# A change to a kernel

A Trainium2 kernel in raw Bass. Each change is traced through the code before it is run; then its result is given, and at the end why.

## The inputs

From the reference program:

~~~python
kernel_name = 'mk_adj_seq_d1_adj_r2_2829be'
_drawn_inputs = setup_inputs
def setup_inputs(seed: int=0):
    np.random.seed(seed)
    _w = jnp.asarray
    def _rec_inputs():
        import jax
        import jax.numpy as jnp
        _gk = jax.random.key(seed)
        x = 7.22e-05 + 1 * jax.random.normal(jax.random.fold_in(_gk, 1), (8, 1024, 256), jnp.float32)
        _a = jax.random.bernoulli(jax.random.fold_in(_gk, 2), 0.00390625, (8, 1024, 1024))
        adj = _a.astype(jnp.int32)
        return (x, adj)
    x, adj = _rec_inputs()
    def _L0_gnn_setup():
        import jax, jax.numpy as jnp
        import numpy as np
        B, N, E, FF, L = (8, 1024, 256, 128, 2)
        LN_EPS = 1e-05
        SCALE = float(np.sqrt(FF))
        def layer_norm(x, g, b):
            m = jnp.mean(x, axis=-1, keepdims=True)
            v = jnp.mean(jnp.square(x - m), axis=-1, keepdims=True)
            return (x - m) * jax.lax.rsqrt(v + LN_EPS) * g + b
        key = jax.random.key(seed)
        ks = jax.random.split(key, 9)
        s = 0.02
        node_fts = jax.random.normal(ks[0], (B, N, E), jnp.float32)
        rel_edges = jax.random.randint(ks[1], (B, N, N), 0, 2, jnp.int32)
        Wq = jax.random.normal(ks[2], (L, FF, E), jnp.float32) * s
        bq = jnp.zeros((L, FF), jnp.float32)
        Wk = jax.random.normal(ks[3], (L, FF, E), jnp.float32) * s
        bk = jnp.zeros((L, FF), jnp.float32)
        Wc = jax.random.normal(ks[4], (L, E, E), jnp.float32) * s
        ln_g = jnp.ones((L, E), jnp.float32)
        ln_b = jnp.zeros((L, E), jnp.float32)
        return {'node_fts': node_fts, 'rel_edges': rel_edges, 'Wq': Wq, 'bq': bq, 'Wk': Wk, 'bk': bk, 'Wc': Wc, 'ln_g': ln_g, 'ln_b': ln_b}
    _L0_gnn_all = _L0_gnn_setup()
    _L0_gnn_in = {k: v for k, v in _L0_gnn_all.items() if k in ('Wq', 'bq', 'Wk', 'bk', 'Wc', 'ln_g', 'ln_b')}
    del _L0_gnn_all
    return {'x': x, 'adj': adj, 'L0_gnn_Wq': _L0_gnn_in['Wq'], 'L0_gnn_bq': _L0_gnn_in['bq'], 'L0_gnn_Wk': _L0_gnn_in['Wk'], 'L0_gnn_bk': _L0_gnn_in['bk'], 'L0_gnn_Wc': _L0_gnn_in['Wc'], 'L0_gnn_ln_g': _L0_gnn_in['ln_g'], 'L0_gnn_ln_b': _L0_gnn_in['ln_b']}
def setup_inputs(seed=0):
    import zlib
    import numpy as np
    out = dict(_drawn_inputs(seed))
    spreads = {'L0_gnn_bq': (0.0, 0.8),
     'L0_gnn_bk': (0.0, 0.8),
     'L0_gnn_ln_g': (1.0, 0.2),
     'L0_gnn_ln_b': (0.0, 0.1)}
    factors = {'L0_gnn_Wq': 2.953, 'L0_gnn_Wk': 2.811}
    for name, (base, spread) in spreads.items():
        noise = np.random.default_rng([zlib.crc32(name.encode()), seed]).standard_normal(out[name].shape)
        drawn = base * np.exp(spread * noise) if base else spread * noise
        out[name] = jnp.asarray(drawn.astype(out[name].dtype))
    for name, factor in factors.items():
        out[name] = (out[name] * factor).astype(out[name].dtype)
    return out
~~~

## The kernel

This version passes the check below. Parts that the changes do not touch are left out, as marked.

~~~python
import concourse.bass as bass
from concourse import mybir
from contextlib import ExitStack
def gnn_kernel(nc, x, adj, wq, bq, wk, bk, wc, ln_g, ln_b, out):
    fp32 = mybir.dt.float32
    fp32r = mybir.dt.float32r
    bf16 = mybir.dt.bfloat16
    fp16 = mybir.dt.float16
    int32 = mybir.dt.int32
    ALU = mybir.AluOpType
    ACT = mybir.ActivationFunctionType
    AX = mybir.AxisListType
    P = 128
    NG, N, D = x.shape
    L, F, _ = wq.shape
    TILES = N // P
    DT = D // P
    PAIRS = NG // 2
    HALF = N // 2
    BANK = 512
    STAGES = 2 * L
    STEPS = STAGES * TILES
    EPS = 1e-5
    PENALTY = -2.0 ** 64
    SCALE = float(F) ** 0.5
    NO_EDGE = -PENALTY / SCALE / 2
    SCHEDULE = [[("z", 2, 0), ("xT", 0, 1)], [("z", 3, 0), ("xT", 1, 1)], [("q", 0, 1)], [("k", 0, 1), ("xT", 2, 1)],
                [("z", 0, 1)], [("z", 1, 1), ("xT", 3, 1)], [("k", 1, 1)], [("q", 1, 1)]]
    AHEAD = [("wqk", 0), ("xT", 0), ("xT", 1), ("xT", 2), ("xT", 3), ("q", 0), ("k", 0), ("k", 1), ("wc", 0),
             ("q", 1)]
    FIRST_SCHEDULE = [[("z", 2, 0)], [("z", 3, 0)], [("peak", 1, 0)], [("xT", 0, 1), ("xT", 1, 1)],
                      [("xT", 2, 1), ("xT", 3, 1)], [("q", 0, 1), ("k", 0, 1)], [("z", 0, 1), ("z", 1, 1)],
                      [("k", 1, 1), ("q", 1, 1)]]
    PEAKS = {2: ("peak", 0, 0), 4: ("peak", 1, 0)}
    FIRST_Q = AHEAD.index(("q", 0))
    BEHIND = [("wqk", 1), ("wc", 1), ("z", 0), ("z", 1)]
    FIRST_GROUPS = len(AHEAD + BEHIND)
    WIDE = FIRST_GROUPS + len(FIRST_SCHEDULE[0])
    WARM_UP = 7
    ADJ_RING = 4
    FIRST_ADJ = 8
    RING = 4
    LAG = 3
    UP = 2.0 ** 15
    EXPONENT = 0x7F800000
    ONE_BIT = 2.0 ** 23
    LEAST_WEIGHT = 2.0 ** -20
    LEAST_REACH = 2.0 ** -12
    HALF_UP = 13
    PRODUCT = 2.0 ** -14
    LATE_NORMS = 4
    NORM_REACH = float(D) ** 0.5
# ... lines 53 to 56 left out
    with ctx:
        def sb(name, shape, dt=fp32):
            return ctx.enter_context(nc.sbuf_tensor(name, shape, dt))
        def pb(name, shape):
            return ctx.enter_context(nc.psum_tensor(name, shape, fp32))
        def sem(name):
            return ctx.enter_context(nc.semaphore(name))
        def split(name, shape):
            return sb(name + "_high", shape, fp16), sb(name + "_low", shape, fp16)
        ident = sb("ident", [P, P])
# ... lines 67 to 71 left out
        table_loaded = sb("table_loaded", [P, 1])
        wqk = [split(f"wqk{k}", [P, 2, DT * F]) for k in range(L)]
        wcT = [split(f"wcT{k}", [P, DT, D]) for k in range(L)]
        nodes = [sb(f"nodes{s}", [P, TILES, D]) for s in range(4)]
        penalty = [sb(f"penalty{s}", [P, TILES, N], bf16) for s in range(2)]
        adj_in = sb("adj_in", [P, ADJ_RING, N], int32)
        spare = [nodes[2 + h][:, :, :].rearrange("p t d -> p (t d)").bitcast(int32) for h in range(2)]
        adj_slot = [adj_in[:, r, :] for r in range(ADJ_RING)] + \
            [spare[h][:, N * i:N * (i + 1)] for h in range(2) for i in range(2)]
        xT = split("xT", [P, DT, N])
        q = [split(f"q{s}", [P, N]) for s in range(2)]
        k = [split(f"k{s}", [P, N]) for s in range(2)]
        z = [sb(f"z{s}", [P, TILES, 2, D], fp16) for s in range(2)]
        masked_scores = sb("masked_scores", [P, N])
        halves16 = [sb(f"halves16_{s}", [P, 2, N], fp16) for s in range(2)]
        landing = [sb(f"landing{s}", [P, N]) for s in range(RING)]
        halvesT = [landing[s][:, :].bitcast(fp16).rearrange("p (c o) -> p c o", o=P) for s in range(RING)]
        wqk_in = landing[0][:, :].rearrange("p (l m d) -> p l m d", l=L, m=2)
        wc_in = landing[1][:, :].rearrange("p (l a d) -> p l a d", l=L, a=DT)
        late_probs = adj_in[:, 0, :].bitcast(fp32)
        peaks = sb("peaks", [P, NG, TILES // 2])
        peak = sb("peak", [P, NG])
# ... lines 94 to 105 left out
        x_up = sb("x_up", [P, NG + 1])
# ... lines 107 to 136 left out
        constants = sem("constants")
        x_in = [[sem(f"x_in{s}{j}") for j in range(TILES // 2)] for s in range(4)]
        stored = [[sem(f"stored{s}{j}") for j in range(TILES // 2)] for s in range(4)]
        adj_arrived = [sem(f"adj_arrived{r}") for r in range(FIRST_ADJ)]
        penalties = sem("penalties")
        early_penalties = sem("early_penalties")
        proj_made = sem("proj_made")
        proj_high = sem("proj_high")
        proj_split = sem("proj_split")
        scores_made = sem("scores_made")
        masked = sem("masked")
        probs_made = sem("probs_made")
        highs16_made = sem("highs16_made")
        lows16_made = sem("lows16_made")
        transposed = [sem(f"transposed{r}") for r in range(RING)]
        peaks_made = sem("peaks_made")
        sums_made = sem("sums_made")
        peak_made = sem("peak_made")
        x_spread = sem("x_spread")
# ... lines 156 to 163 left out
        scale_step = sem("scale_step")
# ... lines 165 to 178 left out
        last_tiles_made = sem("last_tiles_made")
        nodes_made = sem("nodes_made")
        block = ctx.enter_context(nc.Block())
        def dest(kind, j, s, part):
            if kind == "wqk":
                return wqk[j][part][:, :, :]
            if kind == "wc":
                return wcT[j][part][:, :, :]
            if kind == "xT":
                return xT[part][:, :, 2 * P * j:2 * P * (j + 1)]
            if kind == "z":
                return z[s % 2][:, 2 * j:2 * j + 2, part, :]
            return {"q": q, "k": k}[kind][s % 2][part][:, HALF * j:HALF * (j + 1)]
        def node_set(p, s):
            return (p + s // STAGES) % 2 * 2 + s % 2
        def scale_of(p, s):
            return 2 * (p + s // STAGES) + s % 2 if s % STAGES < 2 else NG
        def scale_round(i):
            return {0: 0, 1: 1, NG: 2}.get(i, i // 2 + 2)
        def x_scaled_at(i):
            return 8 * scale_round(i) + 3
        def scaled_at(i):
            return 2 * scale_round(i) + 1
        def z_scaled_at(i):
            return 2 * scale_round(i) + 2
        FIRST_PEAK = TILES + 2
        def peaks_in(p, last, g):
            if p == 0 and g < 2:
                return [(1, 2 * g + i) for i in range(2)]
            i = g - FIRST_PEAK
            return [(2 * (p + 1) + i % 2, i // 2)] if 0 <= i < TILES and not last else []
        EARLY = TILES
        def make_penalty(engine, wait_ge, p, n, made):
            if n < 2 * TILES:
                r, loads = n % FIRST_ADJ, n // FIRST_ADJ + 1
            else:
                r, loads = n % ADJ_RING, 2 + 4 * p + (n - 2 * TILES) // ADJ_RING + 1
            wait_ge(adj_arrived[r], 16 * loads)
            engine.tensor_scalar(penalty[n // TILES % 2][:, n % TILES, :], adj_slot[r], 0.0, PENALTY,
                                 ALU.is_equal, ALU.mult).then_inc(made, 1)
        def bank(n):
            return (proj_ps + ctx_ps)[n % 4] if n < WIDE else proj_ps[n % 2]
        def bank_free(n):
            return n - 3 if n < WIDE else n - 1
        def bank_as(n, kind):
            ps = bank(n)[:, :]
            return ps if kind in ("q", "k") else ps.rearrange("p (a c) -> p a c", a=2)
        def scheduled(last, s, t):
            groups = FIRST_SCHEDULE[t] if s == 0 else SCHEDULE[t]
            groups = groups + ([PEAKS[t]] if s == 2 and t in PEAKS and not last else [])
            return [(kind, j, s + on) for kind, j, on in groups if not (last and s + on >= STAGES)]
        def stage_groups(last, s):
            return [group for t in range(TILES) for group in scheduled(last, s, t)]
        def groups_ahead(last, s):
            return FIRST_GROUPS + sum(len(stage_groups(last, r)) for r in range(s))
        def groups_of(last, g):
            s, t = g // TILES, g % TILES
            made = stage_groups(last, s)
            first = [(kind, j, 0, len(AHEAD) + i) for i, (kind, j) in enumerate(BEHIND)] if g == 0 else []
            return first + [(kind, j, on, groups_ahead(last, s) + made.index((kind, j, on)))
                            for kind, j, on in scheduled(last, s, t)]
        PAIR_GROUPS = sum(len(stage_groups(False, s)) for s in range(1, STAGES + 1))
        def highs_with(p, last, s, n):
            first = [(kind, j, 0) for kind, j in AHEAD + BEHIND]
            kinds = [kind for kind, _, _ in first + [group for r in range(STAGES + 1)
                                                     for group in stage_groups(last, r)]]
            return p * (PAIR_GROUPS - 2) + sum(kind != "peak" for kind in kinds[:n + 1])
        def graph_of(p, s, side):
            return 2 * (p + (s > 0)) + side
        def wholes_before(s, kind, j):
            order = [("q", 0), ("k", 0), ("k", 1), ("q", 1)]
            return 4 * s + order.index((kind, j))
        AHEAD_GROUPS = [(kind, j, 0, i) for i, (kind, j) in enumerate(AHEAD)]
        def split_with(last, kind, j, s):
            if s == 0 and (kind, j) in AHEAD + BEHIND:
                return (AHEAD + BEHIND).index((kind, j)) + 1
            made_in = s if (kind, j, s) in stage_groups(last, s) else s - 1
            return groups_ahead(last, made_in) + stage_groups(last, made_in).index((kind, j, s)) + 1
        FIRST = range(TILES)
        BODY = range(TILES, STEPS + TILES)
        LATE = STEPS - 1
        def tile_of(last, u):
            return {LATE - 1: LATE, LATE: LATE - 1}.get(u, u) if last else u
        def exists(p, last, u):
            return u >= 0 and not (last and u >= STEPS)
        def late_bank(h):
            return proj_ps[h][:, :].rearrange("p (c o) -> p c o", o=P)
        def late_part(part, h):
            first = TILES * part + TILES // 2 * h
            return halvesT[LATE % RING][:, first:first + TILES // 2, :]
        @block.sync
        def _(sp):
            def load_adj(graph, t, r):
                sp.dma_start(adj_slot[r], adj_v[graph, t]).then_inc(adj_arrived[r], 16)
            def load_x(p, side, j):
                into = node_set(p, side)
                sp.dma_start(nodes[into][:, 2 * j:2 * j + 2, :], x_v[2 * p + side, j]).then_inc(x_in[into][j], 16)
            def transpose(p, v):
                sp.wait_ge(lows16_made, p * STEPS + (v + 1))
                if p == 0 and v < L:
                    sp.wait_ge(proj_made, FIRST_GROUPS)
                if v >= RING:
                    sp.wait_ge(ctx_made, p * STEPS + (v - RING + 1))
                sp.dma_start_transpose(halvesT[v % RING],
                                       halves16[v % 2][:, :, :].rearrange("p a i -> p (a i)")
                                       ).then_inc(transposed[v % RING], 16)
            def step(p, last, g):
                s, t = g // TILES, g % TILES
                pair = [(side, (g - TILES * (2 + side) - 7) // 2) for side in range(2)
                        if (g - TILES * (2 + side) - 7) % 2 == 0
                        and 0 <= g - TILES * (2 + side) - 7 < TILES]
                for side, j in pair:
                    made = node_set(p, side)
                    if last and side == 1 and j == TILES // 2 - 1:
                        for i, a in enumerate((1, 0)):
                            sp.wait_ge(last_tiles_made, LATE_NORMS - 1 + i)
                            sp.dma_start(out_v[p * 2 + side, j][:, a, :],
                                         nodes[made][:, 2 * j + a, :]).then_inc(stored[made][j], 16)
                        continue
                    by_pool = TILES * (2 + side) + 2 * j + 2
                    if last and by_pool > STEPS - LATE_NORMS:
                        sp.wait_ge(last_tiles_made, by_pool - (STEPS - LATE_NORMS))
                        by_pool = STEPS - LATE_NORMS
                    sp.wait_ge(nodes_made, p * STEPS + by_pool)
                    sp.dma_start(out_v[p * 2 + side, j],
                                 nodes[made][:, 2 * j:2 * j + 2, :]).then_inc(stored[made][j], 16)
                if exists(p, last, g - 1) and not (last and g - 1 == LATE):
                    transpose(p, g - 1)
                if s == 4 and not last and t < ADJ_RING:
                    sp.wait_ge(penalties, p * 16 + (24 + t + 1 - EARLY))
                    load_adj(p * 2 + 3, ADJ_RING + t, t)
                if s == 1 and not last and t < ADJ_RING:
                    sp.wait_ge(penalties, p * 16 + (16 - EARLY))
                    sp.wait_ge(early_penalties, EARLY)
                    load_adj(p * 2 + 2, t, t)
                if s == 1 and not last and t < TILES // 2:
                    for side in range(2):
                        if p > 0:
                            sp.wait_ge(stored[node_set(p + 1, side)][t], 16 * ((p + 1) // 2))
                        load_x(p + 1, side, t)
                if s == 3 and not last:
                    sp.wait_ge(penalties, p * 16 + (16 + t + 1 - EARLY))
                    load_adj(p * 2 + (2 if t < ADJ_RING else 3), (ADJ_RING + t) % TILES, t % ADJ_RING)
            def load_wqk(layer):
                for m, w in enumerate((wq, wk)):
                    sp.dma_start(wqk_in[:, layer, m, :], w[layer]).then_inc(wqk_arrived[layer], 16)
            load_wqk(0)
            for j in range(TILES // 2):
                load_x(0, 0, j)
            for layer in range(L):
                sp.dma_start(wc_in[:, layer], wc[layer].rearrange("(a p) d -> p a d", p=P)).then_inc(wc_arrived, 16)
            for layer in range(1, L):
                load_wqk(layer)
# ... lines 332 to 337 left out
            for g in FIRST:
                for n in range(2 * g - 2, 2 * g):
                    if 0 <= n < FIRST_ADJ:
                        sp.wait_ge((early_penalties, penalties)[n % 2], n // 2 + 1)
                        load_adj(1, n, n)
                step(0, False, g)
# ... lines 344 to 404 left out
        def _(act):
            act.wait_ge(constants, 2)
            nc.scalar.activation(table_loaded[:, :], ident[:, 0:1], ACT.Exp)
            def projections(p, groups):
                for kind, j, s, n in groups:
                    if kind == "peak":
                        continue
                    act.wait_ge(proj_made, p * PAIR_GROUPS + (n + 1))
                    high, i = dest(kind, j, s, 0), scale_of(p, s)
                    if kind in ("q", "k"):
                        m, whole = ("q", "k").index(kind), p * STAGES * 4 + wholes_before(s, kind, j)
                        act.wait_ge(scaled, scaled_at(i))
                        nc.scalar.activation(bank_as(n, kind), bank_as(n, kind), ACT.Identity, scale=PRODUCT,
                                             bias=b_up[:, i, m:m + 1]).then_inc(whole_made, 1)
                        act.wait_ge(whole_made, whole + 1)
                        nc.scalar.activation(high, bank_as(n, kind), ACT.Identity).then_inc(proj_high, 1)
                    elif kind == "z":
                        nc.scalar.activation(high, bank_as(n, kind), ACT.Identity, scale=PRODUCT).then_inc(proj_high, 1)
                    elif kind == "xT":
                        act.wait_ge(scale_step, x_scaled_at(i))
                        nc.scalar.activation(high, bank_as(n, kind), ACT.Identity,
                                             scale=x_up[:, i:i + 1]).then_inc(proj_high, 1)
                    else:
                        c = j if kind == "wqk" else L + j
                        act.wait_ge(weight_step, 5 if c == 0 else 11)
                        nc.scalar.activation(high, bank_as(n, kind), ACT.Identity,
                                             scale=w_up[:, c:c + 1]).then_inc(proj_high, 1)
            def step(p, last, g):
                if p > 0 or g > 0:
                    projections(p, groups_of(last, g))
                if exists(p, last, g):
                    r = g % RING
                    act.wait_ge(masked, p * STEPS + (g + 1))
                    if p == 0 and g == 0:
                        act.wait_ge(tops_made, 1)
                        act.wait_ge(weight_step, 7)
                    late = last and g == LATE
                    if g > 0 and not late:
                        act.wait_ge(lows16_made, p * STEPS + g)
                    i = scale_of(p, g // TILES)
                    act.wait_ge(scaled, scaled_at(i))
                    nc.scalar.activation(exp_bias[:, r:r + 1], neg_max[:, r:r + 1], ACT.Identity,
                                         scale=exp_scale[:, i:i + 1]).then_inc(bias_ready, 1)
                    act.wait_ge(bias_ready, p * STEPS + (g + 1))
                    nc.scalar.activation(late_probs if late else probs_ps[:, :], masked_scores[:, :], ACT.Exp,
                                         bias=exp_bias[:, r:r + 1], scale=minus_scale[:, i:i + 1],
                                         accum_out=row_sum[:, r:r + 1]).then_inc(probs_made, 1)
                if p == 0 and g == 0:
                    projections(p, groups_of(last, g))
                if last and g == LATE:
                    act.wait_ge(ctx_made, p * STEPS + (g - RING + 1))
                    for h in range(2):
                        act.wait_ge(late_turned, h + 1)
                        nc.scalar.activation(late_part(0, h), late_bank(h), ACT.Identity,
                                             scale=UP).then_inc(late_highs, 1)
                elif exists(p, last, g):
                    act.wait_ge(probs_made, p * STEPS + (g + 1))
                    if g >= 2:
                        act.wait_ge(transposed[(g - 2) % RING], 16 * ((p * STEPS + g - 2) // RING + 1))
                    nc.scalar.activation(halves16[g % 2][:, 0, :], probs_ps[:, :], ACT.Identity,
                                         scale=UP).then_inc(highs16_made, 1)
            projections(0, AHEAD_GROUPS)
            for g in FIRST:
                step(0, False, g)
            for p in range(PAIRS):
                for g in BODY:
                    step(p, p == PAIRS - 1, g)
        @block.vector
        def _(dve):
            def projections(p, last, groups):
                for kind, j, s, n in groups:
                    if kind == "peak":
                        graph = graph_of(p, s, j)
                        dve.wait_ge(proj_made, p * PAIR_GROUPS + (n + 1))
                        nc.vector.tensor_reduce(out=bound[:, graph:graph + 1], in_=bank(n)[:, 0:P], axis=AX.X,
                                                op=ALU.max).then_inc(proj_split, 1)
                        if j == 1:
                            dve.wait_ge(proj_split, p * PAIR_GROUPS + (n + 1))
                            first = graph_of(p, s, 0) if s > 0 else graph
                            graph_scale(first, graph - first + 1)
                        continue
                    dve.wait_ge(proj_high, highs_with(p, last, s, n))
                    high, low = dest(kind, j, s, 0), dest(kind, j, s, 1)
                    if kind in ("q", "k"):
                        nc.vector.tensor_tensor(low, bank_as(n, kind), high, ALU.subtract).then_inc(proj_split, 1)
                        continue
                    if kind == "z":
                        up = PRODUCT
                    elif kind == "xT":
                        i = scale_of(p, s)
                        dve.wait_ge(scale_step, x_scaled_at(i))
                        up = x_up[:, i:i + 1]
                    else:
                        c = j if kind == "wqk" else L + j
                        dve.wait_ge(weight_step, 5 if c == 0 else 11)
                        up = w_up[:, c:c + 1]
                    nc.vector.scalar_tensor_tensor(out=low, in0=bank_as(n, kind), scalar=up, in1=high,
                                                   op0=ALU.mult, op1=ALU.subtract).then_inc(proj_split, 1)
            def chunk_peak(graph, j):
                held = node_set(graph // 2, graph % 2)
                dve.wait_ge(x_in[held][j], 16 * (graph // 4 + 1))
                nc.vector.tensor_reduce(out=peaks[:, graph, j:j + 1],
                                        in_=nodes[held][:, 2 * j:2 * j + 2, :].rearrange("p a d -> p (a d)"),
                                        axis=AX.X, op=ALU.max, apply_absolute_value=True).then_inc(peaks_made, 1)
            def graph_peak(graph):
                dve.wait_ge(peaks_made, TILES // 2 * (graph + 1) if graph < 2 else TILES * (graph // 2 + 1))
                nc.vector.tensor_reduce(out=peak[:, graph:graph + 1], in_=peaks[:, graph, :], axis=AX.X,
                                        op=ALU.max).then_inc(peak_made, 1)
# ... lines 513 to 530 left out
            def reach_floor(layer):
                dve.wait_ge(tops_made, 1)
                dve.wait_ge(weight_step, 6 * layer + 6)
                nc.vector.tensor_scalar(floor[:, layer:layer + 1], top[:, 1 + layer:2 + layer], LEAST_REACH,
                                        inverse_reach[:, layer:layer + 1], ALU.max, ALU.mult).then_inc(floors_made, 1)
# ... lines 536 to 564 left out
            def z_scale(i, count, layer):
                cols = slice(i, i + count)
                dve.wait_ge(scale_step, 8 * scale_round(i) + 4)
                dve.wait_ge(weight_step, 11)
                nc.vector.tensor_scalar(z_down[:, cols], x_down[:, cols], w_down[:, L + layer:L + layer + 1], 0.5,
                                        ALU.mult, ALU.mult).then_inc(scaled, 1)
            def layer_scale():
                dve.wait_ge(vectors_in, 32)
                for at, v_sb in ((0, gain), (1, shift)):
                    nc.vector.tensor_reduce(out=later_top[:, at:at + 1], in_=v_sb[:, 0, :], axis=AX.X, op=ALU.max,
                                            apply_absolute_value=True).then_inc(later_tops, 1)
                dve.wait_ge(later_tops, 2)
                nc.vector.tensor_scalar(later_top[:, 2:3], later_top[:, 0:1], NORM_REACH, later_top[:, 1:2],
                                        ALU.mult, ALU.add).then_inc(later_tops, 1)
                dve.wait_ge(later_tops, 3)
                x_scale(NG, 1, later_top[:, 2:3], 1)
                qk_scale(NG, 1, 1)
                z_scale(NG, 1, 1)
            def graph_scale(graph, count):
                x_scale(graph, count, bound[:, graph:graph + count], 0)
                qk_scale(graph, count, 0)
                z_scale(graph, count, 0)
            def last_centre(p, u):
                r = tile_of(True, u) % RING
                dve.wait_ge(moments_made, p * STEPS + (u + 1))
                dve.wait_ge(vectors_in, 32)
                nc.vector.scalar_tensor_tensor(out=y[:, r, :], in0=y[:, r, :], scalar=moments[:, r, 0:1],
                                               in1=gain[:, L - 1, :], op0=ALU.subtract,
                                               op1=ALU.mult).then_inc(last_norm_step, 1)
            def last_norm(p, u):
                tile = tile_of(True, u)
                i, r = u - (STEPS - LATE_NORMS), tile % RING
                dve.wait_ge(last_rstd_made, i + 1)
                dve.wait_ge(last_norm_step, i + 1)
                nc.vector.scalar_tensor_tensor(out=nodes[node_set(p, tile // TILES)][:, tile % TILES, :],
                                               in0=y[:, r, :], scalar=last_rstd[:, i:i + 1],
                                               in1=shift[:, L - 1, :], op0=ALU.mult,
                                               op1=ALU.add).then_inc(last_tiles_made, 1)
            def step(p, last, g):
                s, t = g // TILES, g % TILES
                u, v = g - LAG - 1, g - 2
                if exists(p, last, g):
                    if s == 0:
                        dve.wait_ge((early_penalties, penalties)[t % 2], t // 2 + 1)
                    elif t == 0 and s % STAGES < 2:
                        if s == 1:
                            dve.wait_ge(early_penalties, EARLY)
                        dve.wait_ge(penalties, p * 16 + (16 * (s // STAGES) + 8 * (s % STAGES + 1) - EARLY))
                    if g > 0:
                        dve.wait_ge(probs_made, p * STEPS + g)
# ... lines 615 to 620 left out
                if last and g - 1 == LATE:
                    for h in range(2):
                        dve.wait_ge(late_highs, h + 1)
                        nc.vector.scalar_tensor_tensor(out=late_part(1, h), in0=late_bank(h), scalar=UP,
                                                       in1=late_part(0, h),
                                                       op0=ALU.mult, op1=ALU.subtract).then_inc(late_lows, 1)
                elif exists(p, last, g - 1):
                    r = (g - 1) % 2
                    dve.wait_ge(highs16_made, p * STEPS + g)
                    nc.vector.scalar_tensor_tensor(out=halves16[r][:, 1, :], in0=probs_ps[:, :], scalar=UP,
                                                   in1=halves16[r][:, 0, :],
                                                   op0=ALU.mult, op1=ALU.subtract).then_inc(lows16_made, 1)
                projections(p, last, groups_of(last, g))
                if exists(p, last, v):
# ... lines 635 to 641 left out
                if exists(p, last, u):
# ... lines 643 to 646 left out
                    if u >= RING:
                        dve.wait_ge(nodes_made, p * STEPS + (tile - RING + 1))
                    nc.vector.scalar_tensor_tensor(out=y[:, r, :], in0=ctx_ps[u % 2][:, 0:D],
                                                   scalar=weight[:, r:r + 1],
                                                   in1=nodes[node_set(p, u // TILES)][:, tile % TILES, :],
                                                   op0=ALU.mult, op1=ALU.add).then_inc(y_made, 1)
                if exists(p, last, v):
                    r = v % RING
                    dve.wait_ge(inverted, 2 * (p * STEPS + v) + 2)
                    nc.vector.tensor_tensor(weight[:, r:r + 1], inverse[:, r:r + 1], has_edge[:, r:r + 1],
                                            ALU.mult).then_inc(weighted, 1)
                if exists(p, last, u):
                    r = tile_of(last, u) % RING
# ... lines 660 to 675 left out
                for graph, j in peaks_in(p, last, g):
                    chunk_peak(graph, j)
                if p == 0 and g == 1:
                    graph_peak(1)
                if g == FIRST_PEAK + TILES - 1 and not last:
                    for side in range(2):
                        graph_peak(2 * (p + 1) + side)
                if p == 0 and g == 2:
                    layer_scale()
            dve.wait_ge(wqk_arrived[0], 32)
            nc.vector.tensor_reduce(out=sums[:, 0:1], in_=wqk_in[:, 0], axis=AX.XY, op=ALU.add,
                                    apply_absolute_value=True).then_inc(sums_made, 1)
            weight_scale(0, 0, 1)
            projections(0, False, AHEAD_GROUPS[:1])
            for j in range(TILES // 2):
                chunk_peak(0, j)
            graph_peak(0)
            dve.wait_ge(biases_in, 32)
            nc.vector.tensor_reduce(out=b_sum[:, :], in_=b_sb[:, :, :].rearrange("p m l -> p l m"), axis=AX.X,
                                    op=ALU.add, apply_absolute_value=True).then_inc(b_sums_made, 1)
            dve.wait_ge(x_spread, 1)
            nc.vector.tensor_reduce(out=top[:, :],
                                    in_=probs_ps[:, BANK:BANK + (1 + L) * P].rearrange("p (a c) -> p a c", c=P),
                                    axis=AX.X, op=ALU.max).then_inc(tops_made, 1)
            reach_floor(0)
            x_scale(0, 1, top[:, 0:1], 0)
# ... lines 702 to 721 left out
        def _(pe):
            def product(ps, terms):
                for i, (a, b) in enumerate(terms):
                    last = nc.tensor.matmul(ps, a, b, start=i == 0, stop=i == len(terms) - 1)
                return last
            def three(high_low_a, high_low_b):
                (ah, al), (bh, bl) = high_low_a, high_low_b
                return [(ah, bh), (ah, bl), (al, bh)]
            def projection(p, last, kind, j, s, n):
                layer = s // 2 % L
                free = bank_free(n)
                if kind in ("q", "k"):
                    free = max(free, split_with(last, "xT", 2 * j + 1, s))
                if kind == "z":
                    free = max(free, split_with(last, "xT", j, s))
                if s == 0 and kind in ("q", "z"):
                    free = max(free, split_with(last, "wqk" if kind == "q" else "wc", 0, 0))
                if free > 0:
                    pe.wait_ge(proj_split, p * PAIR_GROUPS + free)
                if kind in ("wqk", "wc"):
                    if kind == "wqk":
                        pe.wait_ge(wqk_arrived[j], 32)
                    else:
                        pe.wait_ge(wc_arrived, 16 * L)
                    for a in range(2):
                        for d in range(DT):
                            src = wqk_in[:, j, a, d * P:(d + 1) * P] if kind == "wqk" else \
                                wc_in[:, j, a, d * P:(d + 1) * P]
                            at = (a * DT + d) * P if kind == "wqk" else d * D + a * P
                            done = nc.tensor.transpose(bank(n)[:, at:at + P], src, ident[:, :])
                elif kind == "xT":
                    held = node_set(p, s)
                    if layer == 0:
                        pe.wait_ge(x_in[held][j], 16 * ((p + s // STAGES) // 2 + 1))
                    else:
                        pe.wait_ge(nodes_made, p * STEPS + (TILES * (s - 2) + 2 * j + 2))
                    for a in range(2):
                        for d in range(DT):
                            done = nc.tensor.transpose(bank_as(n, kind)[:, d, a * P:(a + 1) * P],
                                                       nodes[held][:, 2 * j + a, d * P:(d + 1) * P], ident[:, :])
                elif kind == "z":
                    high_low_w = wcT[layer]
                    for a in range(2):
                        c = (2 * j + a) * P
                        done = product(bank(n)[:, a * D:(a + 1) * D],
                                       [pair for d in range(DT)
                                        for pair in three([part[:, d, c:c + P] for part in xT],
                                                          [part[:, d, :] for part in high_low_w])])
                else:
                    m = 0 if kind == "q" else 1
                    done = product(bank(n)[:, :],
                                   [pair for d in range(DT)
                                    for pair in three([part[:, m, d * F:(d + 1) * F] for part in wqk[layer]],
                                                      [part[:, d, HALF * j:HALF * (j + 1)] for part in xT])])
                done.then_inc(proj_made, 1)
            def peak_spread(p, side, s, n):
                pe.wait_ge(proj_split, p * PAIR_GROUPS + bank_free(n))
                graph = graph_of(p, s, side)
                pe.wait_ge(peak_made, graph + 1)
                nc.tensor.transpose(bank(n)[:, 0:P], peak[:, graph:graph + 1].to_broadcast([P, P]),
                                    ident[:, :]).then_inc(proj_made, 1)
            def step(p, last, g):
                s, t = g // TILES, g % TILES
                side = s % 2
                if exists(p, last, g):
                    if t == 0:
                        pe.wait_ge(proj_split, p * PAIR_GROUPS + max(split_with(last, "k", 1, s),
                                                                     split_with(last, "q", 0, s)))
                    if t == TILES // 2:
                        pe.wait_ge(proj_split, p * PAIR_GROUPS + split_with(last, "q", 1, s))
                    if g > 0:
                        pe.wait_ge(masked, p * STEPS + g)
                    rows = slice(t * P, (t + 1) * P)
                    (qh, ql), (kh, kl) = q[side], k[side]
                    halves = [(scores_ps[:, HALF * h:HALF * (h + 1)], slice(HALF * h, HALF * (h + 1)))
                              for h in range(2)]
                    for ps, cols in halves:
                        nc.tensor.matmul(ps, qh[:, rows], kh[:, cols], start=True, stop=False)
                        nc.tensor.matmul(ps, qh[:, rows], kl[:, cols], start=False, stop=False)
                    for ps, cols in halves:
                        done = nc.tensor.matmul(ps, ql[:, rows], kh[:, cols], start=False, stop=True)
                    done.then_inc(scores_made, 1)
                for kind, j, of, n in groups_of(last, g):
                    if kind == "peak":
                        peak_spread(p, j, of, n)
                    else:
                        projection(p, last, kind, j, of, n)
                if last and g == LATE + 1:
                    pe.wait_ge(probs_made, p * STEPS + g)
                    for h in range(2):
                        for i in range(TILES // 2):
                            c = TILES // 2 * h + i
                            done = nc.tensor.transpose(late_bank(h)[:, i, :], late_probs[:, c * P:(c + 1) * P],
                                                       ident[:, :])
                        done.then_inc(late_turned, 1)
                u = g - LAG
                if exists(p, last, u):
                    tile = tile_of(last, u)
                    if u % TILES == 0:
                        pe.wait_ge(proj_split, p * PAIR_GROUPS + split_with(last, "z", 3, u // TILES))
                    if u >= 2:
                        pe.wait_ge(y_made, p * STEPS + (u - 1))
                    zz, ps = z[u // TILES % 2], ctx_ps[u % 2][:, 0:D]
                    late = last and tile == LATE
                    if not late:
                        pe.wait_ge(transposed[tile % RING], 16 * ((p * STEPS + tile) // RING + 1))
                    for i in range(TILES):
                        if late and i % (TILES // 2) == 0:
                            pe.wait_ge(late_lows, i // (TILES // 2) + 1)
                        high, low = halvesT[tile % RING][:, i, :], halvesT[tile % RING][:, TILES + i, :]
                        nc.tensor.matmul(ps, high, zz[:, i, 0, :], start=i == 0, stop=False)
                        nc.tensor.matmul(ps, high, zz[:, i, 1, :], start=False, stop=False)
                        done = nc.tensor.matmul(ps, low, zz[:, i, 0, :], start=False, stop=i == TILES - 1)
                    done.then_inc(ctx_made, 1)
# ... lines 836 to 838 left out
            def spread_reach(at, reaches, made):
                for a, reached in enumerate(reaches):
                    done = nc.tensor.transpose(probs_ps[:, at + a * P:at + (a + 1) * P], reached.to_broadcast([P, P]),
                                               ident[:, :])
                done.then_inc(made, 1)
# ... lines 844 to 863 left out
_INS = ['x', 'adj', 'L0_gnn_Wq', 'L0_gnn_bq', 'L0_gnn_Wk', 'L0_gnn_bk', 'L0_gnn_Wc', 'L0_gnn_ln_g', 'L0_gnn_ln_b']
def kernel(**inputs):
# ... lines 866 to 871 left out
    for name in _INS:
        a = _np.ascontiguousarray(inputs[name])
        arrays[f"in_{name}"] = a
        args.append(nc.dram_tensor(f"in_{name}", a.shape, _mybir.dt.from_np(a.dtype), kind="ExternalInput").ap())
    args.append(nc.dram_tensor("out_0", inputs["x"].shape, _mybir.dt.float32, kind="ExternalOutput").ap())
# ... lines 877 to 880 left out
~~~

## The check

Each version is built for the chip and then run in the instruction-level simulator with its race detector on. The run must end, and the outputs must be finite and agree with the reference within bounds. A version can fail by a data race, a semaphore race, a deadlock, NaN or inf, wrong values, a read of memory that it has not written, or a refusal by the build. The simulator fills memory that was never written with NaN and refuses most reads of bytes that still belong to an earlier tile. The race detector takes semaphore waits and drains, with what follows from them, as order. Queue order serves between TensorE's matmuls and transposes, except in the row-tile case below; on another engine it does not order a compute instruction's write after an earlier compute instruction's read, whatever the distance. It also counts as data races, when nothing orders them, two engines on one PSUM bank and 32-partition quadrant, reads included; two matmuls from different row tiles of one tiling mode into one bank and quadrant; and two Pool instructions in which different Q7 cores both read or both write the same 16 partitions, the cores being counted from each operand's start partition. A wait on an engine's compute instruction covers its earlier compute instructions. Most reads of SBUF or PSUM bytes last written under another tensor's name are refused, padding included.

## Change 1, to the kernel above

~~~diff
--- before.py
+++ after.py
@@ -24,13 +24,15 @@
     PENALTY = -2.0 ** 64
     SCALE = float(F) ** 0.5
     NO_EDGE = -PENALTY / SCALE / 2
-    SCHEDULE = [[("z", 2, 0), ("xT", 0, 1)], [("z", 3, 0), ("xT", 1, 1)], [("q", 0, 1)], [("k", 0, 1), ("xT", 2, 1)],
-                [("z", 0, 1)], [("z", 1, 1), ("xT", 3, 1)], [("k", 1, 1)], [("q", 1, 1)]]
+    SCHEDULE = [[("z", 2, 0)], [("z", 3, 0)], [("q", 1, 0)], [("q", 0, 1)], [("k", 0, 1)], [("z", 0, 1)], [("z", 1, 1)],
+                [("k", 1, 1)]]
+    HALVED = {0: [0], 1: [1], 3: [2], 4: [3]}
+    FIRST_HALVED = {3: [0, 1], 4: [2, 3]}
     AHEAD = [("wqk", 0), ("xT", 0), ("xT", 1), ("xT", 2), ("xT", 3), ("q", 0), ("k", 0), ("k", 1), ("wc", 0),
              ("q", 1)]
-    FIRST_SCHEDULE = [[("z", 2, 0)], [("z", 3, 0)], [("peak", 1, 0)], [("xT", 0, 1), ("xT", 1, 1)],
-                      [("xT", 2, 1), ("xT", 3, 1)], [("q", 0, 1), ("k", 0, 1)], [("z", 0, 1), ("z", 1, 1)],
-                      [("k", 1, 1), ("q", 1, 1)]]
+    FIRST_SCHEDULE = [[("z", 2, 0)], [("z", 3, 0)], [("peak", 1, 0)], [],
+                      [], [("q", 0, 1), ("k", 0, 1)], [("z", 0, 1), ("z", 1, 1)],
+                      [("k", 1, 1)]]
     PEAKS = {2: ("peak", 0, 0), 4: ("peak", 1, 0)}
     FIRST_Q = AHEAD.index(("q", 0))
     BEHIND = [("wqk", 1), ("wc", 1), ("z", 0), ("z", 1)]
@@ -78,7 +80,8 @@
         spare = [nodes[2 + h][:, :, :].rearrange("p t d -> p (t d)").bitcast(int32) for h in range(2)]
         adj_slot = [adj_in[:, r, :] for r in range(ADJ_RING)] + \
             [spare[h][:, N * i:N * (i + 1)] for h in range(2) for i in range(2)]
-        xT = split("xT", [P, DT, N])
+        xT = sb("xT", [P, TILES, 2, DT, P], fp16)
+        x_halves = [sb(f"x_halves{r}", [P, 2, 2, D], fp16) for r in range(2)]
         q = [split(f"q{s}", [P, N]) for s in range(2)]
         k = [split(f"k{s}", [P, N]) for s in range(2)]
         z = [sb(f"z{s}", [P, TILES, 2, D], fp16) for s in range(2)]
@@ -143,6 +146,9 @@
         proj_made = sem("proj_made")
         proj_high = sem("proj_high")
         proj_split = sem("proj_split")
+        x_highs_made = sem("x_highs_made")
+        x_lows_made = sem("x_lows_made")
+        xT_landed = [sem(f"xT_landed{j}") for j in range(TILES // 2)]
         scores_made = sem("scores_made")
         masked = sem("masked")
         probs_made = sem("probs_made")
@@ -185,7 +191,7 @@
             if kind == "wc":
                 return wcT[j][part][:, :, :]
             if kind == "xT":
-                return xT[part][:, :, 2 * P * j:2 * P * (j + 1)]
+                return xT[:, 2 * j:2 * j + 2, part, :, :].rearrange("p a d o -> p a (d o)")
             if kind == "z":
                 return z[s % 2][:, 2 * j:2 * j + 2, part, :]
             return {"q": q, "k": k}[kind][s % 2][part][:, HALF * j:HALF * (j + 1)]
@@ -254,6 +260,16 @@
                 return (AHEAD + BEHIND).index((kind, j)) + 1
             made_in = s if (kind, j, s) in stage_groups(last, s) else s - 1
             return groups_ahead(last, made_in) + stage_groups(last, made_in).index((kind, j, s)) + 1
+        def halved_in(last, g):
+            s, t = g // TILES, g % TILES
+            if last and s + 1 >= STAGES:
+                return []
+            return [(j, s + 1) for j in (FIRST_HALVED if s == 0 else HALVED).get(t, [])]
+        def halved(p, s, j):
+            return TILES // 2 * (STAGES * p + s - 1) + j
+        def xT_read(p, last, s, j):
+            return p * PAIR_GROUPS + max(split_with(last, kind, of, s - 1)
+                                         for kind, of in (("z", j), ("q", j // 2), ("k", j // 2)))
         FIRST = range(TILES)
         BODY = range(TILES, STEPS + TILES)
         LATE = STEPS - 1
@@ -282,6 +298,13 @@
                 sp.dma_start_transpose(halvesT[v % RING],
                                        halves16[v % 2][:, :, :].rearrange("p a i -> p (a i)")
                                        ).then_inc(transposed[v % RING], 16)
+            def turn_x(p, last, s, j):
+                n = halved(p, s, j)
+                sp.wait_ge(x_lows_made, n + 1)
+                sp.wait_ge(proj_made, xT_read(p, last, s, j))
+                sp.dma_start_transpose(xT[:, 2 * j:2 * j + 2, :, :, :].rearrange("p a h d o -> p (a h d) o"),
+                                       x_halves[n % 2][:, :, :, :].rearrange("p a h d -> p (a h d)")
+                                       ).then_inc(xT_landed[j], 16)
             def step(p, last, g):
                 s, t = g // TILES, g % TILES
                 pair = [(side, (g - TILES * (2 + side) - 7) // 2) for side in range(2)
@@ -302,6 +325,9 @@
                     sp.wait_ge(nodes_made, p * STEPS + by_pool)
                     sp.dma_start(out_v[p * 2 + side, j],
                                  nodes[made][:, 2 * j:2 * j + 2, :]).then_inc(stored[made][j], 16)
+                if g > 0:
+                    for j, of in halved_in(last, g - 1):
+                        turn_x(p, last, of, j)
                 if exists(p, last, g - 1) and not (last and g - 1 == LATE):
                     transpose(p, g - 1)
                 if s == 4 and not last and t < ADJ_RING:
@@ -429,6 +455,17 @@
                         act.wait_ge(weight_step, 5 if c == 0 else 11)
                         nc.scalar.activation(high, bank_as(n, kind), ACT.Identity,
                                              scale=w_up[:, c:c + 1]).then_inc(proj_high, 1)
+            def halve_x(p, s, j):
+                n, held, i = halved(p, s, j), node_set(p, s), scale_of(p, s)
+                if s // 2 % L == 0:
+                    act.wait_ge(x_in[held][j], 16 * ((p + s // STAGES) // 2 + 1))
+                else:
+                    act.wait_ge(nodes_made, p * STEPS + (TILES * (s - 2) + 2 * j + 2))
+                act.wait_ge(scale_step, x_scaled_at(i))
+                if n >= 2:
+                    act.wait_ge(xT_landed[(n - 2) % (TILES // 2)], 16 * ((n - 2) // (TILES // 2) + 1))
+                nc.scalar.activation(x_halves[n % 2][:, :, 0, :], nodes[held][:, 2 * j:2 * j + 2, :], ACT.Identity,
+                                     scale=x_up[:, i:i + 1]).then_inc(x_highs_made, 1)
             def step(p, last, g):
                 if p > 0 or g > 0:
                     projections(p, groups_of(last, g))
@@ -463,6 +500,8 @@
                         act.wait_ge(transposed[(g - 2) % RING], 16 * ((p * STEPS + g - 2) // RING + 1))
                     nc.scalar.activation(halves16[g % 2][:, 0, :], probs_ps[:, :], ACT.Identity,
                                          scale=UP).then_inc(highs16_made, 1)
+                for j, of in halved_in(last, g):
+                    halve_x(p, of, j)
             projections(0, AHEAD_GROUPS)
             for g in FIRST:
                 step(0, False, g)
@@ -600,6 +639,13 @@
                                                in0=y[:, r, :], scalar=last_rstd[:, i:i + 1],
                                                in1=shift[:, L - 1, :], op0=ALU.mult,
                                                op1=ALU.add).then_inc(last_tiles_made, 1)
+            def halve_x(p, s, j):
+                n, held, i = halved(p, s, j), node_set(p, s), scale_of(p, s)
+                dve.wait_ge(x_highs_made, n + 1)
+                dve.wait_ge(scale_step, x_scaled_at(i))
+                nc.vector.scalar_tensor_tensor(out=x_halves[n % 2][:, :, 1, :], in0=nodes[held][:, 2 * j:2 * j + 2, :],
+                                               scalar=x_up[:, i:i + 1], in1=x_halves[n % 2][:, :, 0, :],
+                                               op0=ALU.mult, op1=ALU.subtract).then_inc(x_lows_made, 1)
             def step(p, last, g):
                 s, t = g // TILES, g % TILES
                 u, v = g - LAG - 1, g - 2
@@ -682,6 +728,8 @@
                         graph_peak(2 * (p + 1) + side)
                 if p == 0 and g == 2:
                     layer_scale()
+                for j, of in halved_in(last, g):
+                    halve_x(p, of, j)
             dve.wait_ge(wqk_arrived[0], 32)
             nc.vector.tensor_reduce(out=sums[:, 0:1], in_=wqk_in[:, 0], axis=AX.XY, op=ALU.add,
                                     apply_absolute_value=True).then_inc(sums_made, 1)
@@ -730,10 +778,13 @@
             def projection(p, last, kind, j, s, n):
                 layer = s // 2 % L
                 free = bank_free(n)
-                if kind in ("q", "k"):
-                    free = max(free, split_with(last, "xT", 2 * j + 1, s))
-                if kind == "z":
-                    free = max(free, split_with(last, "xT", j, s))
+                if kind in ("q", "k", "z"):
+                    chunks = [j] if kind == "z" else [2 * j, 2 * j + 1]
+                    for c in chunks:
+                        if s == 0:
+                            free = max(free, split_with(last, "xT", c, s))
+                        else:
+                            pe.wait_ge(xT_landed[c], 16 * (STAGES * p + s))
                 if s == 0 and kind in ("q", "z"):
                     free = max(free, split_with(last, "wqk" if kind == "q" else "wc", 0, 0))
                 if free > 0:
@@ -750,29 +801,26 @@
                             at = (a * DT + d) * P if kind == "wqk" else d * D + a * P
                             done = nc.tensor.transpose(bank(n)[:, at:at + P], src, ident[:, :])
                 elif kind == "xT":
-                    held = node_set(p, s)
-                    if layer == 0:
-                        pe.wait_ge(x_in[held][j], 16 * ((p + s // STAGES) // 2 + 1))
-                    else:
-                        pe.wait_ge(nodes_made, p * STEPS + (TILES * (s - 2) + 2 * j + 2))
+                    pe.wait_ge(x_in[0][j], 16)
                     for a in range(2):
                         for d in range(DT):
-                            done = nc.tensor.transpose(bank_as(n, kind)[:, d, a * P:(a + 1) * P],
-                                                       nodes[held][:, 2 * j + a, d * P:(d + 1) * P], ident[:, :])
+                            done = nc.tensor.transpose(bank_as(n, kind)[:, a, d * P:(d + 1) * P],
+                                                       nodes[0][:, 2 * j + a, d * P:(d + 1) * P], ident[:, :])
                 elif kind == "z":
                     high_low_w = wcT[layer]
                     for a in range(2):
-                        c = (2 * j + a) * P
+                        c = 2 * j + a
                         done = product(bank(n)[:, a * D:(a + 1) * D],
                                        [pair for d in range(DT)
-                                        for pair in three([part[:, d, c:c + P] for part in xT],
+                                        for pair in three([xT[:, c, part, d, :] for part in range(2)],
                                                           [part[:, d, :] for part in high_low_w])])
                 else:
                     m = 0 if kind == "q" else 1
-                    done = product(bank(n)[:, :],
+                    done = product(bank(n)[:, :].rearrange("p (t o) -> p t o", o=P),
                                    [pair for d in range(DT)
                                     for pair in three([part[:, m, d * F:(d + 1) * F] for part in wqk[layer]],
-                                                      [part[:, d, HALF * j:HALF * (j + 1)] for part in xT])])
+                                                      [xT[:, TILES // 2 * j:TILES // 2 * (j + 1), part, d, :]
+                                                       for part in range(2)])])
                 done.then_inc(proj_made, 1)
             def peak_spread(p, side, s, n):
                 pe.wait_ge(proj_split, p * PAIR_GROUPS + bank_free(n))
~~~

### Trace

1. The hunks in order.
- SCHEDULE loses its `xT` groups and gets `("q", 1, 0)` at t=2. HALVED and FIRST_HALVED appear, and FIRST_SCHEDULE loses `xT` and `("q",1,1)`.
- `xT` becomes one fp16 tensor [P,8,2,2,128], and `x_halves` 0/1 [P,2,2,256] fp16 are new.
- Semaphores `x_highs_made`, `x_lows_made` and `xT_landed[0..3]` are added.
- `dest("xT")` takes the new layout. Helpers `halved_in`, `halved` and `xT_read` are added.
- SP gets `turn_x`, a DMA transpose from x_halves into xT. ACT and DVE each get a `halve_x` at the end of a step.
- PE q/k/z wait on `xT_landed` for s>0 and index the new xT. PE transposes remain only for s=0.

2. Group counts. Stage 0 makes z2,z3,peak,q0,k0,z0,z1,k1, which is 8. Each SCHEDULE stage makes z2,z3,q1,q0,k0,z0,z1,k1, which is 8, plus 2 peaks at s=2. PAIR_GROUPS = 34, FIRST_GROUPS = 14 and WIDE = 15. For p=1, stage 1's first group has n=22 and ACT waits for proj_made 34+23=57. Pair 0 makes 14+8+34=56, so the numbers agree. `highs_with` gives 32+22=54, against 14+7+32=53 made earlier, plus one.

3. Does `split_with("k",1,1)` in a later pair point at the wrong group? It falls back to stage 0, giving 14+7+1 plus 34p. The true group is stage 4 of pair p-1, also at index 7, after 14+8+8+10+8=48=14+34 groups. The peak in stage 0 sits at index 2, exactly where q1 sits in stage 4, so q0, k0, z0, z1 and k1 have equal indices.

4. Whole counts. `order = [("q",0),("k",0),("k",1),("q",1)]`. The stream is q0,k0,k1 of stage s+1 at t=3,4,7, then its q1 at t=2 of its own stage, before the next q0 at t=3. Pair crossing: q1 of s=5 is made as s=1 of p+1, whole (p+1)*16+7. The order holds.

5. Is the late q1 ready in time? Its rows are used from t=4, and PE waits there for `split_with(last, "q", 1, s)`, which finds the group in stage s itself. In the last pair q1 of stage 3 is kept, since s+0 < 4, and s=4 is dropped. The overwritten half of q[s%2] was last read in stage s-2, and ACT writes after a proj_made that PE raises later.

6. Banks. n=14 uses ctx_ps (14%4=2). n=15 uses proj_ps[1], last used by 13, with free=14. n=16 uses proj_ps[0] with free=15. Later groups alternate with n-1, so the previous user is always split.

7. Numbering of `halved`: p=0 stage 1 gives 0..3, stage 5 gives 16..19, and p=1 stage 2 starts at 20. No repeat and no gap. ACT's `(n-2)%4` and `16*((n-2)//4+1)` name the landing of transpose n-2, which last read slot n%2. For n=4 that is xT_landed[2] at 16. PE's `16 * (STAGES * p + s)` is 16 at stage 1 and 80 at p=0, s=5, matching one increment of 16 per chunk per stage.

8. Does the DMA overwrite xT before its readers finish? `xT_read` takes z j, q j//2 and k j//2 of the preceding stage. Chunk 2 needs z2 (t=0), q1 (t=2) and k1 (earlier), and is turned at SP step t=4; chunk 3 at t=5. Chunks 0 and 1 need only groups of the stage before. For s=1 the thresholds are 13, 14, 15 and 16, from BEHIND z0, z1 and stage 0's z2, z3. PE itself waited for the ACT and DVE halves, or for the prior landing, so write-after-write is ordered too.

9. Layout. Columns of x_halves run (a,h,d), 1024 wide, in eight blocks of 128. The destination is `"p a h d o -> p (a h d) o"`, block for block. PE reads `xT[:, c, part, d, :]`: features on partitions, nodes on columns. The q/k rhs is four tiles of 128, and the bank is viewed [p,4,128], 512 columns. The s=0 path writes `bank_as[:, a, d*P..]` and dest (a,(d o)), which agrees. The source is 2-byte, 128 partitions, into SBUF, issued from SP as the Trainium skill's DMA page requires; all transposes stay on that one stream, which avoids the corruption it warns of.

10. Is the scale still right when partitions are nodes instead of features? `x_up[:, i:i+1]` is a per-partition operand. `bound` comes from a spread of peaks over all partitions, and later_top from gain and shift rows. z_down comes from x_down and must serve other partition meanings as well. x_scale is left out, but nothing printed makes the value vary by partition.

11. Nodes as a moved read. ACT waits for x_in or nodes_made; DVE waits for `x_highs_made`, so it follows ACT. The next writer of those nodes acts after a DVE y_made/moments chain later than DVE's halve_x, which covers ACT's read as well. x_halves: the DVE low write of n+2 follows the ACT high write of n+2, which follows landing n.

12. Deadlock at the first stage. ACT at t=4 wants landing of j=0,1, issued in SP step 4, which needs DVE's end of step 3 and early/penalties ≥ 4. Producers of these are partly left out; DVE's printed wait at t=3 already asks `t // 2 + 1` =2 of one, and tile 6,7 penalties by t=7. SP step 4 had to pass for transpose(3), which ACT's step 5 needs through `transposed[(g-2)%RING]`; the new need comes one step sooner. Would it stall if a penalty 4 came only in DVE step 5 or later? The printed lines show no such placement: the loads for graph 1 into slots 6 and 7 are meant at g=4, after use.

13. Deadlock in the body. At g=12 ACT waits for nodes_made 8, tile 7, whose y DVE makes at g=11 (u=g-4). Of ACT's step 12, DVE step 12 needs only the projections before its own halve_x, and tile 7's y and moments are already made at g=11, so tile 7's chain advances. SP's turn at g=13 follows DVE's end of 12. PE q0 at t=3 needs landings of SP steps t=1,2, and k1 at t=7 those of t=4,5. At s=3, SP's penalty wait at t=0 precedes the t=1 turn, but ACT step 3 already needs the SP step 2 transpose. No cycle appears.

14. Space: xT stays 8 KiB, x_halves adds 4 KiB; the printed large tensors total about 160 KiB, well under the roughly 208 KiB usable. Six semaphores are few.

15. Weighing. No fault follows from the printed lines. The riskiest access is turn_x's overwrite of xT chunks 2 and 3 after the delayed q1, closed by `sp.wait_ge(proj_made, xT_read(p, last, s, j))`. Remaining doubt is a stall in the first stage through the left-out penalty makers. The forecast is a pass.

Verdict before the run: it passes the check (chance of passing: 82 in 100).

### Result

The version passed the check. It also gave the right result on a Trainium2 chip.

## Why change 1 passed

A near version deadlocked:

~~~text
DeadlockException: Deadlock detected!
simulate(): machine quiescent with 20 timeline(s) still parked — deadlock:
  core 0 I-1217: parked on SemWait { wait: SyncWait { sync_type: semaphore, id: 185, ant_name: Some("moments_made"), wait_mode: sem_ge_imm, wait_value: Some(32), wait_reg: None }, receive_overhead_ns: 35 }
  core 0 I-2800: parked on SemWait { wait: SyncWait { sync_type: semaphore, id: 148, ant_name: Some("proj_made"), wait_mode: sem_ge_imm, wait_value: Some(52), wait_reg: None }, receive_overhead_ns: 4 }
[cut]
~~~

From that version to this one:

~~~diff
--- before.py
+++ after.py
@@ -263,5 +263,5 @@
         def halved_in(last, g):
             s, t = g // TILES, g % TILES
-            if last and s + 1 >= STAGES or s >= STAGES:
+            if last and s + 1 >= STAGES:
                 return []
             return [(j, s + 1) for j in (FIRST_HALVED if s == 0 else HALVED).get(t, [])]
@@ -269,6 +269,4 @@
             return TILES // 2 * (STAGES * p + s - 1) + j
         def xT_read(p, last, s, j):
-            if p > 0 and s == 1:
-                p, last, s = p - 1, False, STAGES + 1
             return p * PAIR_GROUPS + max(split_with(last, kind, of, s - 1)
                                          for kind, of in (("z", j), ("q", j // 2), ("k", j // 2)))
~~~

The riskiest place is the pair boundary. The loop `for g in BODY` covers g=8 to 39, so stage 0 runs only once, in FIRST. The xT chunks for stage 1 of the next pair must therefore be halved and turned during stage 4, as stage 5. The line `if last and s + 1 >= STAGES:` leaves stage 4 enabled in every pair but the last. Each `xT_landed` then gets its fifth landing from stage 5, and PE's wait `16 * (STAGES * p + s)`, which is 80 for p=0, s=5, is met.

The near version added `or s >= STAGES`, so at p=0 each `xT_landed` stops at 64. The first stage-5 group is `("q", 0, 1)` at t=3 of stage 4. Groups before it number 14+8+8+10+8+3 = 51, so ACT waits for proj_made 52, the value in the message. PE is likely parked on xT_landed ≥ 80; its timeline is not in the part shown. The moments_made ≥ 32 wait is likely a consequence: DVE blocks in step g=35, at that group's proj_high, before the y of u=31.

The rule is from the code: each count waited for needs an instruction that raises it.

The trace in hindsight. Step 7 decided it: it numbers stage 5 as 16..19 and sets 80 beside one increment of 16 per chunk per stage. It did not quote the guard in `halved_in` that makes stage 5 exist. Step 13 tested stages 1 and 3 but not stage 4, where the near version hung.

Recounted: PAIR_GROUPS 34, waits 57 and 54, thresholds 13 to 16, nodes_made 8 at g=12, tensors 160 KiB.

Step 10 rested on the left-out x_scale, and step 12 on left-out penalty makers. The passing run settles both for the simulator. The correct result on the chip, given separately, shows the scale and layout right there for the run made.

To carry over. When work for the next round is made in the tail of the current one, check at the round boundary that the guard on the producer admits every stage whose count a consumer waits for, and exempts only the last round.
